# A change to a kernel

A Trainium2 kernel in Tile for eight cores. Each change is traced through the code before it is run; then its result is given, and at the end why.

## The inputs

From the reference program:

~~~python
kernel_name = 'mk_adaln_d1_jaxref_r4_f7cf9a'
~~~

The reference program's inputs, by name, type and shape, before any split over the cores:

~~~text
L0_attn_x: bfloat16 [4, 1024, 512]
L0_attn_ln1_g: bfloat16 [512]
L0_attn_ln1_b: bfloat16 [512]
L0_attn_ln2_g: bfloat16 [512]
L0_attn_ln2_b: bfloat16 [512]
L0_attn_tm_w: bfloat16 [512]
L0_attn_tm_u: bfloat16 [512]
L0_attn_tm_mu_r: bfloat16 [512]
L0_attn_tm_mu_k: bfloat16 [512]
L0_attn_tm_mu_v: bfloat16 [512]
L0_attn_tm_Wr: bfloat16 [512, 512]
L0_attn_tm_Wk: bfloat16 [512, 512]
L0_attn_tm_Wv: bfloat16 [512, 512]
L0_attn_tm_Wout: bfloat16 [512, 512]
L0_attn_cm_mu_r: bfloat16 [512]
L0_attn_cm_mu_k: bfloat16 [512]
L0_attn_cm_Wr: bfloat16 [512, 512]
L0_attn_cm_Wk: bfloat16 [512, 512]
L0_attn_cm_Wv: bfloat16 [512, 512]
L0_ffn_Wr: bfloat16 [8, 512]
L0_ffn_Wg: bfloat16 [8, 352, 512]
L0_ffn_Wu: bfloat16 [8, 352, 512]
L0_ffn_Wd: bfloat16 [8, 512, 352]
L0_ffn_Wsg: bfloat16 [704, 512]
L0_ffn_Wsu: bfloat16 [704, 512]
L0_ffn_Wsd: bfloat16 [512, 704]
L0_c: bfloat16 [4, 512]
L0_wmod: bfloat16 [512, 3072]
~~~

## The kernel

This version passes the check below. Parts that the changes do not touch are left out, as marked.

~~~python
import concourse.bass as bass
import concourse.tile as tile
from concourse import mybir
from concourse.libnrt import PhysicalAddress
from concourse.replica_groups import get_dma_mask_from_physical, logical_to_physical_core_id
BF = mybir.dt.bfloat16
F16 = mybir.dt.float16
F32 = mybir.dt.float32
I32 = mybir.dt.int32
U16 = mybir.dt.uint16
ALU = mybir.AluOpType
ACTF = mybir.ActivationFunctionType
AXX = mybir.AxisListType.X
ET = mybir.EngineType
AX = ("core_a", "core_b", "hbm")
# ... lines 16 to 22 stand in the diff
    s = {"L0_attn_x": (AB, None, None)}
    for w in TW:
        s["L0_attn_" + w] = (AB, "hbm")
    for w in ("Wg", "Wu", "Wd"):
        s["L0_ffn_" + w] = (AX, None, None)
    s["L0_ffn_Wsg"] = ("hbm", AB)
    s["L0_ffn_Wsu"] = ("hbm", AB)
    s["L0_ffn_Wsd"] = (AB, "hbm")
    return s
def kernel(tc, ins, outs):
# ... lines 33 to 36 left out
    V, S, G, PE, SP = nc.vector, nc.scalar, nc.gpsimd, nc.tensor, nc.sync
    import contextlib
    es = contextlib.ExitStack()
    with es:
        pool = lambda n, b=1: es.enter_context(tc.sbuf_pool(name=n, bufs=b))
        cp, wp, ap_, kp = pool("const"), pool("wts"), pool("act"), pool("work", 2)
        ps = es.enter_context(tc.psum_pool(name="ps", bufs=3))
        pt_cm = tc.psum_pool(name="pt", bufs=1)
        pt = pt_cm.__enter__()
        ep_cm = tc.sbuf_pool(name="early", bufs=1)
        ep = ep_cm.__enter__()
        mm = lambda: ps.tile([128, 512], F32, tag="mm", name="mm")
        ma = lambda: pt.tile([128, 512], F32, tag="ma", name="ma", bufs=2)
        tq = lambda: pt.tile([128, 1024], BF, tag="ma", name="tq", bufs=2)
        mb = lambda: pt.tile([128, 512], F32, tag="mb", name="mb", bufs=1)
        tp = lambda: pt.tile([128, 1024], BF, tag="tp", name="tp", bufs=2)
        man = contextlib.ExitStack()
        man.enter_context(tc.manual_schedule(engines={ET.PE, ET.Activation, ET.DVE, ET.Pool}))
        big = lambda i: ap_.tile([128, 4112], BF, tag=f"big{i}", name=f"big{i}")
# ... lines 56 to 58 left out
        wm = big(1)[:, 0:4096].rearrange("p (k n) -> p k n", k=4)
        wmod = ins["L0_wmod"][:, :].rearrange("(k p) n -> p k n", p=128)
        S.dma_start(out=wm[:, :, 512:1024], in_=wmod[:, :, 512:1024])
        S.dma_start(out=wm[:, :, 0:512], in_=wmod[:, :, 0:512])
        vrowA = kp.tile([6, 512], BF, tag="r2", name="vrowA")
        vrowB = kp.tile([12, 512], BF, tag="t2", name="vrowB")
        cown = kp.tile([1, 512], BF, tag="z", name="cown")
        xhr = kp.tile([2, 512], BF, tag="z", name="xhr")
        call = kp.tile([4, 512], BF, tag="t2", name="call")
# ... lines 68 to 77 left out
        for i, v in enumerate(vecA):
            SP.dma_start(out=vrowA[i:i + 1, :], in_=A(v)[:].unsqueeze(0))
# ... lines 80 to 94 left out
        G.memset(zerob[:], 0.0)
        ident = cp.tile([128, 128], BF, name="ident")
        G.memset(ident[:], 0.0)
        G.affine_select(out=ident[:], in_=ident[:], compare_op=ALU.not_equal, fill=1.0, base=0,
                        pattern=[[-1, 128]], channel_multiplier=1)
# ... lines 100 to 103 left out
        G.memset(mhalf[:], -0.5)
        onesm = cp.tile([128, 128], BF, name="onesm")
        G.memset(onesm[:], 1.0 / 512)
        mtab = cp.tile([128, 8, 5], F32, name="mtab")
        G.memset(mtab[:], 0.0)
        G.memset(mtab[:, 1:8:2, 0:1], 1.0)
        for b in range(4):
            G.memset(mtab[:, 2 * b:2 * b + 2, 1 + b:2 + b], 1.0)
# ... lines 112 to 114 left out
        for i, v in enumerate(vecB):
            SP.dma_start(out=vrowB[i:i + 1, :], in_=A(v)[:].unsqueeze(0))
# ... lines 117 to 119 left out
        onesb = cp.tile([128, 128], BF, name="onesb")
        G.memset(onesb[:], 1.0)
        tri = cp.tile([128, 128], BF, name="tri")
        G.memset(tri[:], 1.0)
        G.affine_select(out=tri[:], in_=tri[:], compare_op=ALU.is_gt, fill=0.0, base=0,
                        pattern=[[1, 128]], channel_multiplier=-1)
        io = lambda t, pat, **kw: G.iota(t, pat, allow_small_or_imprecise_dtypes=True, **kw)
        iota8 = cp.tile([128, 8], F32, name="iota8")
# ... lines 128 to 137 stand in the diff
        io(pidx[:], [[0, 1]], base=0, channel_multiplier=1)
        plo = cp.tile([128, 2], I32, name="plo")
        plof = cp.tile([128, 2], F32, name="plof")
        Qm = cp.tile([128, 128], F16, name="Qm")
        R8 = cp.tile([128, 8], F32, name="R8")
        def consts_v():
            V.tensor_scalar(plo[:, 0:1], pidx[:], 15, None, ALU.bitwise_and)
            V.tensor_scalar(plo[:, 1:2], pidx[:], 4, None, ALU.arith_shift_right)
            V.tensor_copy(plof[:], plo[:])
            V.tensor_scalar(Qm[:], it16[:].rearrange("p a b -> p (a b)"), plof[:, 0:1], None, ALU.is_equal)
            V.tensor_scalar(R8[:], iota8[:], plof[:, 1:2], None, ALU.is_equal)
# ... lines 149 to 151 left out
        src4 = wp.tile([128, 2848], BF, name="src4")
        src5 = wp.tile([128, 1536], BF, name="src5")
        dst1 = wp.tile([128, 8, 768], BF, name="dst1")
        dst2 = wp.tile([128, 8, 1024], BF, name="dst2")
        dst3 = wp.tile([128, 8, 1096], BF, name="dst3")
        dst4 = wp.tile([128, 8, 2848], BF, name="dst4")
        dst5 = wp.tile([128, 8, 1536], BF, name="dst5")
        def src_1():
            p = tp()
            for i in range(3):
                for j in range(2):
                    PE.transpose(p[:, (i * 2 + j) * 128:(i * 2 + j + 1) * 128], nat1[:, i, j * 128:(j + 1) * 128], ident[:])
            S.copy(src1[:].rearrange("p a b -> p (a b)"), p[:, 0:768])
        def src_2():
            p = tp()
            for i in range(4):
                for j in range(2):
                    PE.transpose(p[:, (i * 2 + j) * 128:(i * 2 + j + 1) * 128], nat1[:, 3 + i, j * 128:(j + 1) * 128], ident[:])
# ... lines 170 to 175 left out
        def src_3():
            p = tq()
            for i in range(2):
                for a in range(4):
                    PE.transpose(p[:, i * 352 + a * 88:i * 352 + (a + 1) * 88], natg[0:88, i, a, :], ident[0:88, 0:88])
            q = tq()
            for f, (f0, fn) in enumerate(FT):
                PE.transpose(q[0:fn, f * 128:(f + 1) * 128], natsd[:, f0:f0 + fn], ident[:])
# ... lines 184 to 199 left out
            (S.copy if eng == "S" else V.tensor_copy)(src4[:, i * 1408 + k2_ * 704:i * 1408 + (k2_ + 1) * 704], p[:, 0:704])
# ... lines 201 to 205 left out
            (S.copy if eng == "S" else V.tensor_copy)(src5[0:fn, f * 512:(f + 1) * 512], p[0:fn, 0:512])
# ... lines 207 to 266 left out
        cc_cm = tc.collective(replica_groups=GROUPS, shared_outs=[dst1[:], dst2[:], dst3[:], dst4[:], dst5[:]], sems=10)
        cc1 = cc_cm.__enter__()
        def gather(i, d, s_):
            sap = s_[:].rearrange("p a b -> p (a b)") if len(s_.shape) == 3 else s_[:]
            inc = cc1.remote_dma_broadcast_einops(d[:], sap, remote_sem=cc1.sems[i], repeat="R p f -> S p R f",
                                                  local_sem=cc1.sems[5 + i])
            cc1.wait_inc(cc1.sems[5 + i], G.remote_dma_broadcast_local_sem_inc, acquire_for_writing=[s_[:]])
# ... lines 274 to 297 left out
        def powr(dst, src, n):
            G.tensor_scalar(dst, src, EPS, None, ALU.add)
            G.tensor_tensor(dst, dst, mhalf[:, 0:n], ALU.pow)
        def rstd(st_):
            powr(st_[1][:], st_[0][:, :, 1], 2)
        def apply(st_, u, dst, src, eng):
            mv, rs = st_
            if eng == "S":
                nm = kp.tile([128, 1], F32, tag="nm", bufs=4, name="nm")
                V.scalar_tensor_tensor(nm[:], mv[:, u, 0:1], -1.0, rs[:, u:u + 1], ALU.mult, ALU.mult)
                S.activation(dst, src, ACTF.Identity, bias=nm[:], scale=rs[:, u:u + 1])
            else:
                V.tensor_scalar(dst, src, mv[:, u, 0:1], rs[:, u:u + 1], ALU.subtract, ALU.mult)
        class Halo:
            def __init__(self, src, n):
                self.src, self.n = src, n
            def sums(self):
                n = self.n
                e = kp.tile([128, 4, 4], F32, tag="he", name="he")[:, :, 0:2 * n]
                hl = kp.tile([128, 2, 4, 4], BF, tag="hl", name="hl")[:, :, :, 0:2 * n]
# ... lines 318 to 328 left out
            def stat(self):
                n = self.n
                self.m = kp.tile([128, 4], F32, tag="hm_", name="hm_")
                V.tensor_copy(self.m[:, 0:2 * n], self.p[:, 0:2 * n])
                q = kp.tile([128, 2], F32, tag="hq", name="hq")
# ... lines 334 to 337 left out
                z = kp.tile([128, 4, 2], F32, tag="hz", name="hz")
                V.tensor_sub(z[:, :, 0:n], self.src, self.m[:, 0:n].unsqueeze(1).to_broadcast([128, 4, n]))
                self.z = z
            def out(self, dst, sc_, of_):
                n, z = self.n, self.z
                V.tensor_mul(z[:, :, 0:n], z[:, :, 0:n], self.q[:, 0:n].unsqueeze(1).to_broadcast([128, 4, n]))
                V.tensor_mul(z[:, :, 0:n], z[:, :, 0:n], sc_.to_broadcast([128, 4, n]))
                V.tensor_add(dst, z[:, :, 0:n], of_.to_broadcast([128, 4, n]))
        def transposed(pz, z, u):
            for k in range(4):
                PE.transpose(pz[:, k * 256 + u * 128:k * 256 + (u + 1) * 128], z[:, k * 128:(k + 1) * 128], ident[:])
        h_sb = ap_.tile([128, 4, 512], BF, tag="h_sb", name="h_sb")
        hT = ap_.tile([128, 4, 514], BF, tag="hT", name="hT")
        xa = ap_.tile([128, 2052], BF, tag="xa", name="xa")[:, 0:2048].rearrange("p (t d) -> p t d", t=4)
        h2T = ap_.tile([128, 2052], BF, tag="h2T", name="h2T")[:].rearrange("p (k n) -> p k n", k=4)
        hraw = cp.tile([128, 4, 2], F32, name="hraw")
        zt2 = lambda: kp.tile([128, 2, 512], BF, tag="z", name="z", bufs=2)
        zt = cp.tile([128, 4, 2], F32, name="zt")
# ... lines 356 to 363 stand in the diff
            cur = [srcT[:, k, lo + soff:lo + soff + n] for k in range(4)]
            prv = [srcT[:, k, lo + soff - 1:lo + soff - 1 + n] for k in range(4)]
            def one(i, k):
                d, mu, way = dsts[i], mus[i], ways[i]
                if i == 0:
                    V.tensor_sub(dl[:, k, 0:n], cur[k], prv[k])
                if way == "G":
                    S.activation(d[:, k, lo:lo + n], dl[:, k, 0:n], ACTF.Identity, scale=vc(mu, k))
                    G.tensor_tensor(d[:, k, lo:lo + n], d[:, k, lo:lo + n], prv[k], ALU.add)
                elif way == "S":
                    S.activation(d[:, k, lo:lo + n], dl[:, k, 0:n], ACTF.Identity, scale=vc(mu, k))
                    V.tensor_add(d[:, k, lo:lo + n], d[:, k, lo:lo + n], prv[k])
                else:
                    V.scalar_tensor_tensor(d[:, k, lo:lo + n], dl[:, k, 0:n], vc(mu, k), prv[k], ALU.mult, ALU.add)
            return [[(lambda i=i, k=k: one(i, k)) for k in range(4)] for i in range(len(dsts))]
        def run(l):
            for f in l:
                f()
        def rkv_pe(g, dt):
            lo, n = (0, 257) if g == 0 else (257, 256)
            pr, pk, pv_ = mm(), mm(), ma() if g == 0 and dt in (1, 2) else mb()
            for w, p, src in ((1, pk, xk), (0, pr, xr), (2, pv_, xv)):
                for ct in range(4):
                    PE.matmul(p[:, 0:n], lhs1(w, ct, dt), src[:, ct, lo:lo + n], start=(ct == 0), stop=(ct == 3))
            return pr, pk, pv_
        def rkv_post(g, dt, ps_):
            lo, n = (0, 257) if g == 0 else (257, 256)
            pr, pk, pv_ = ps_
            ks_ = kp.tile([128, 257], BF, tag="sk", name="sk")
            S.activation(ks_[:, 0:n], pk[:, 0:n], ACTF.Sigmoid, bias=ub[:, dt:dt + 1])
            rs_ = kp.tile([128, 257], BF, tag="sr", name="sr")
            S.activation(rs_[:, 0:n], pr[:, 0:n], ACTF.Sigmoid)
            vs_ = kp.tile([128, 257], BF, tag="sv", name="sv")
            V.tensor_mul(vs_[:, 0:n], pv_[:, 0:n], ks_[:, 0:n])
            V.tensor_mul(rw[:, dt, lo:lo + n], vs_[:, 0:n], rs_[:, 0:n])
        def rkv(g, dt):
            rkv_post(g, dt, rkv_pe(g, dt))
        def wout(g):
            pp = []
            for u in range(2):
                tt = g * 2 + u
                p = ma()
                PE.matmul(p[:], ident[:], h_sb[:, tt, :], start=True, stop=False)
                for ct in range(4):
                    PE.matmul(r4(p), rw[:, ct, 1 + tt * 128:129 + tt * 128], row2(0, ct), start=False, stop=(ct == 3))
                pp.append(p)
            return pp
# ... lines 411 to 417 left out
        gb = cp.tile([128, 512], BF, name="gb")
# ... lines 419 to 422 left out
            mv_ = cp.tile([128, 16], F32, name="mvl")
# ... lines 424 to 434 left out
        def late_dg(mv_, o):
            dgs = []
            for k in range(4):
                dg = kp.tile([128, 128], BF, tag="dA", name="dg", bufs=4)
                V.tensor_scalar(dg[:], ident[:], mv_[:, o + k:o + k + 1], None, ALU.mult)
                dgs.append(dg)
            return dgs
        def late_row(dst, dgs):
            p = mm()
            for k in range(4):
                PE.matmul(p[:, k * 128:(k + 1) * 128], onesb[:], dgs[k][:], start=True, stop=True)
            S.copy(dst[:], p[:])
        k2 = ap_.tile([128, 4, 514], BF, tag="hT", name="k2")
        def s2_base(g):
            for tt in (2 * g, 2 * g + 1):
                G.tensor_tensor(xa[:, tt, :], xa[:, tt, :], ga[:], ALU.mult)
                G.tensor_tensor(xa[:, tt, :], xa[:, tt, :], x_sb[:, tt, :], ALU.add)
        def s2_k(g, dt):
            lo = g * 256
            p = mm()
            for ct in range(4):
                PE.matmul(p[:, 0:256], lhs2(2, ct, dt), xk[:, ct, lo:lo + 256], start=(ct == 0), stop=(ct == 3))
            rk = kp.tile([128, 256], BF, tag="rk", name="rk")
            S.activation(rk[:], p[:, 0:256], ACTF.Relu)
            V.tensor_mul(k2[:, dt, lo:lo + 256], rk[:], rk[:])
        def s2_r(tt):
            p = mm()
            for ct in range(4):
                PE.matmul(r4(p), xr[:, ct, tt * 128:(tt + 1) * 128], row2(1, ct), start=(ct == 0), stop=(ct == 3))
            r2 = kp.tile([128, 512], BF, tag="r2", name="r2")
            S.activation(r2[:], p[:], ACTF.Sigmoid)
            V.tensor_mul(r2[:], r2[:], ga[:])
            return r2
        def s2_v(tt, r2):
            p = mm()
            for ct in range(4):
                PE.matmul(r4(p), k2[:, ct, tt * 128:(tt + 1) * 128], row2(3, ct), start=(ct == 0), stop=(ct == 3))
            t = kp.tile([128, 512], BF, tag="t2", name="t2")
            V.tensor_mul(t[:], p[:], r2[:])
            V.tensor_add(x1[:, tt, :], t[:], xa[:, tt, :])
        rt = [dict(), dict()]
        t_ = lambda g, shape, dt_, name: ap_.tile(shape, dt_, name=f"{name}{g}")
        def r_logits(g):
            p = mm()
            for u in range(2):
                for k in range(4):
                    PE.matmul(p[:, u * 8:u * 8 + 8], hms[g][:, u * 128:(u + 1) * 128, k], wrT[:, k, :], start=(k == 0), stop=(k == 3))
            m8 = t_(g, [128, 2, 8], F32, "m8")
            ix = t_(g, [128, 2, 8], mybir.dt.uint32, "ix")
            for u in range(2):
                V.max(m8[:, u, :], p[:, u * 8:u * 8 + 8])
            for u in range(2):
                V.max_index(ix[:, u, :], m8[:, u, :], p[:, u * 8:u * 8 + 8])
            ixf = t_(g, [128, 2, 2], F32, "ixf")
            V.tensor_copy(ixf[:], ix[:, :, 0:2].rearrange("p u c -> p c u"))
            M = t_(g, [128, 2, 2, 8], BF, "M")
            V.tensor_tensor(M[:].rearrange("p c u e -> p (c u) e"), iota8[:].unsqueeze(1).to_broadcast([128, 4, 8]),
                            ixf[:].rearrange("p c u -> p (c u)").unsqueeze(2).to_broadcast([128, 4, 8]), ALU.is_equal)
            Ms = t_(g, [128, 2, 8], BF, "Ms")
# ... lines 494 to 529 stand in the diff
            rt[g].update(sl=sl, lo=lo, hi=hi)
        def r_lists(g):
            p = mm()
# ... lines 533 to 566 stand in the diff
            w = t_(g, [128, 2, 2], F32, "w")
            V.tensor_mul(w[:], e1[:, :, 0:2], sm2[:].unsqueeze(2).to_broadcast([128, 2, 2]))
            rt[g]["w"] = w
        def overflow(rr, fp):
            flag = nc.values_load(rr[0]["cnti"][0:1, 8:9], engines=[ET.PE, ET.Activation, ET.DVE], min_val=0, max_val=512,
                                  skip_runtime_bounds_check_because="a count of the 512 tokens of a core")
            with tc.If(flag > R):
                for g in range(2):
                    dense(g, rr[g], fp, (bases, x1)[g])
        def dense(g, r, fp, base):
                hm = hms[g]
                wf = fp.tile([128, 2, 8], F32, tag="wf", name="wf")
                wg = fp.tile([128, 2, 8], F32, tag="wg", name="wg")
                V.tensor_mul(wf[:], r["M"][:, 0], r["w"][:, :, 0:1].to_broadcast([128, 2, 8]))
                V.tensor_mul(wg[:], r["M"][:, 1], r["w"][:, :, 1:2].to_broadcast([128, 2, 8]))
                V.tensor_add(wf[:], wf[:], wg[:])
                acc = [kp.tile([128, 512], F32, tag="dl", name="acc") for u in range(2)]
                for u in range(2):
                    V.memset(acc[u][:], 0.0)
                for e in range(8):
                    gu = fp.tile([128, 3, 256], BF, tag="fgu", name="fgu")
                    for f, (f0, fn) in enumerate(FT):
# ... lines 589 to 593 left out
                        sl = fp.tile([128, 256], BF, tag="fsl", name="fsl")
                        S.activation(sl[0:fn, :], pg[0:fn, 0:256], ACTF.Silu)
                        V.tensor_mul(gu[0:fn, f, :], sl[0:fn, :], pu[0:fn, 0:256])
                    for u in range(2):
                        p = mm()
                        for f, (f0, fn) in enumerate(FT):
                            PE.matmul(p[:], gu[0:fn, f, u * 128:(u + 1) * 128], dst5[0:fn, e, f * 512:(f + 1) * 512], start=(f == 0), stop=(f == 2))
                        V.scalar_tensor_tensor(acc[u][:], p[:], wf[:, u, e:e + 1], acc[u][:], ALU.mult, ALU.add)
                for u in range(2):
                    V.tensor_mul(acc[u][:], acc[u][:], gb[:])
                    V.tensor_add(base[:, g * 2 + u, :], base[:, g * 2 + u, :], acc[u][:])
                V.memset(r["w"][:], 0.0)
        def shared(g):
            hm = hms[g]
            gu = w1[:, 4096:5632].rearrange("p (h f n) -> p h f n", h=2, f=3)
            def up(hh, f):
                f0, fn = FT[f]
                pp = mm()
                for j in range(2):
                    for k in range(4):
                        PE.matmul(pp[0:fn, j * 256:(j + 1) * 256], dst3[:, k * 2 + hh, j * 352 + f0:j * 352 + f0 + fn], hm[:, :, k], start=(k == 0), stop=(k == 3))
                sl = late.tile([128, 256], BF, tag="sl", name="sl", bufs=2)
                S.activation(sl[0:fn, :], pp[0:fn, 0:256], ACTF.Silu)
                V.tensor_mul(gu[0:fn, hh, f, :], sl[0:fn, :], pp[0:fn, 256:512])
            def down(u):
                tt = g * 2 + u
                p = mm()
                for hh in range(2):
                    for f, (f0, fn) in enumerate(FT):
                        PE.matmul(r4(p), gu[0:fn, hh, f, u * 128:(u + 1) * 128], dst3[0:fn, hh:8:2, 704 + f * 128:704 + (f + 1) * 128],
                                  start=(hh == 0 and f == 0), stop=(hh == 1 and f == 2))
                t = kp.tile([128, 512], BF, tag="t2", name="t2")
# ... lines 626 to 686 stand in the diff
        xsrc = lambda g: [x_sb[:, g * 2 + u, :] for u in range(2)]
        hsrc = lambda g: [h_sb[:, g * 2 + u, :] for u in range(2)]
        c_own()
        mul_a = lambda g: V.tensor_mul(hz_(g), hz_(g), a_bc[:].unsqueeze(1).to_broadcast([128, 2, 512]))
        add_s = lambda g: V.tensor_add(hz_(g), hz_(g), s_bc[:].unsqueeze(1).to_broadcast([128, 2, 512]))
        st0 = [newstat() for g in range(2)]
        for u in range(2):
            bn(st0[0], u, xsrc(0)[u])
        rstd(st0[0])
        pa = mod_row(wm[:, :, 512:1024])
        S.activation(a_bc[:], pa[:], ACTF.Identity, bias=1.0)
# ... lines 698 to 719 left out
        H0.out(hraw[:], mcol[:, 4:8].unsqueeze(2), mcol[:, 0:4].unsqueeze(2))
# ... lines 721 to 730 left out
        gather(1, dst2, src2)
        vecs_a()
        s3 = src_3()
        pz0 = tp()
        for u in range(2):
            transposed(pz0, z10[:, u], u)
# ... lines 737 to 741 left out
        evac(lambda k: hT[:, k, 2:258], pz0, g1_, b1_)
        H1.out(zt[:], vcA[:, :, 0:1], vcA[:, :, 1:2])
        V.tensor_scalar(hT[:, :, 0:2], zt[:], maskc, None, ALU.mult)
        xvr = big(1)[:].rearrange("p (a k n) -> p a k n", a=2, k=4)
        xv, rw = xvr[:, 0], xvr[:, 1]
        M3 = ("tm_mu_k", "tm_mu_r", "tm_mu_v")
        m0 = mixes((xk, xr, xv), hT, M3, 0, 257, 1, "VVG")
        src_3c(*s3)
        gather(2, dst3, src3)
        run(m0[0][0:2])
        z11 = zt2()
        for u in range(2):
            apply(st1[1], u, z11[:, u], hsrc(1)[u], "V")
        run(m0[0][2:4])
        pz1 = tp()
        for u in range(2):
            transposed(pz1, z11[:, u], u)
        run(m0[2])
        src_4(0, 0, "S")
# ... lines 761 to 779 stand in the diff
        src_5(0, "S")
        src_5(1, "S")
# ... lines 782 to 787 stand in the diff
        rstd(st2[0])
        H2 = Halo(xah[:], 1)
        H2.sums()
        src_5(2, "S")
        gather(4, dst5, src5)
        rkv(1, 1)
        H2.sums_pe()
        H2.stat()
        q12 = rkv_pe(1, 2)
        z20 = zt2()
        apply(st2[0], 1, z20[:, 1], pp0[1][:], "S")
        apply(st2[0], 0, z20[:, 0], pp0[0][:], "V")
# ... lines 800 to 821 stand in the diff
        for dt in range(4):
            s2_k(0, dt)
        s2_base(0)
        z21 = zt2()
        apply(st2[1], 1, z21[:, 1], pp1[1][:], "S")
        apply(st2[1], 0, z21[:, 0], pp1[0][:], "V")
        r20 = [s2_r(tt) for tt in (0, 1)]
# ... lines 829 to 835 stand in the diff
        late = es.enter_context(tc.sbuf_pool(name="late", bufs=1))
# ... lines 837 to 843 stand in the diff
        n1 = mixes((xk, xr), h2T, N2, 256, 256, 1, "VG")
        run(n1[0])
# ... lines 846 to 878 stand in the diff
        r_slots(0)
# ... lines 880 to 915 stand in the diff
        down_e(7, *prev)
        cc_cm.__exit__(None, None, None)
        with tc.collective(replica_groups=GROUPS, shared_outs=[land[:, :, :, :]], sems=4) as cc:
            def send(g):
                for arm in tc.SwitchCoreId([ET.Pool, ET.SP]):
                    rank = arm.logical % 8
                    dst = logical_to_physical_core_id(arm.logical - rank, arm.node_id_4)
                    pa = PhysicalAddress.from_phys(dst, node_id=arm.node_id_4)
                    if rank == 0:
                        if g == 0:
                            cc.wait_entry_barrier(synchronizes=[land[:, :, :, :]])
                        due = sum(get_dma_mask_from_physical(logical_to_physical_core_id(arm.logical + i, arm.node_id_4), dst).bit_count()
                                  for i in range(1, 8))
                        for tt in (2 * g, 2 * g + 1):
                            cc.wait_inc(cc.sems[tt], due, acquire=[land[:, tt, :, :]])
                            SP.dma_start(out=of[0, tt], in_=outT[tt])
                            SP.dma_start(out=of[1:8, tt], in_=land[1:8, tt, :, :])
                    else:
                        mask = get_dma_mask_from_physical(arm.pa.phys, dst)
                        for tt in (2 * g, 2 * g + 1):
# ... lines 936 to 945 stand in the diff
~~~

## The check

Each version is built for the chip and then run in the instruction-level simulator with its race detector on. The run must end, and the outputs must be finite and agree with the reference within bounds. A version can fail by a data race, a semaphore race, a deadlock, NaN or inf, wrong values, a read of memory that it has not written, or a refusal by the build. The simulator fills memory that was never written with NaN and refuses most reads of bytes that still belong to an earlier tile. Tile gives a tile its slot at its first write; tiles of one tag take their slots in the order in which the code first writes them, while other ready work may be reordered; a deadlock over slots is found when the kernel is built. The race detector takes semaphore waits and drains, with what follows from them, as order. Queue order serves between TensorE's matmuls and transposes, except in the row-tile case below; on another engine it does not order a compute instruction's write after an earlier compute instruction's read, whatever the distance. It also counts as data races, when nothing orders them, two engines on one PSUM bank and 32-partition quadrant, reads included; two matmuls from different row tiles of one tiling mode into one bank and quadrant; and two Pool instructions in which different Q7 cores both read or both write the same 16 partitions, the cores being counted from each operand's start partition. A wait on an engine's compute instruction covers its earlier compute instructions. Most reads of SBUF or PSUM bytes last written under another tensor's name are refused, padding included.

## Change 1, to the kernel above

~~~diff
--- before.py
+++ after.py
@@ -16,7 +16,7 @@
 AB = ("core_a", "core_b")
 EPS = 1e-5
 GROUPS = [list(range(8))]
-R = 252
+R = 126
 FT = [(0, 128), (128, 128), (256, 96)]
 TW = ("tm_Wr", "tm_Wk", "tm_Wv", "tm_Wout", "cm_Wr", "cm_Wk", "cm_Wv")
 def input_shard_spec():
@@ -128,10 +128,10 @@
         io(iota8[:], [[1, 8]], base=0, channel_multiplier=0)
         it16 = cp.tile([128, 8, 16], F16, name="it16")
         io(it16[:], [[0, 8], [1, 16]], base=0, channel_multiplier=0)
-        it128 = cp.tile([128, 128], F16, name="it128")
-        io(it128[:], [[16, 128]], base=0, channel_multiplier=0)
-        val4 = cp.tile([128, 4], F32, name="val4")
-        io(val4[:], [[512, 4]], base=0, channel_multiplier=4)
+        it64 = cp.tile([128, 64], F16, name="it64")
+        io(it64[:], [[16, 64]], base=0, channel_multiplier=0)
+        val4 = cp.tile([128, 2], F32, name="val4")
+        io(val4[:], [[512, 2]], base=0, channel_multiplier=4)
         ebase = cp.tile([128, 16], F32, name="ebase")
         G.memset(ebase[:], 2.718281828459045)
         pidx = cp.tile([128, 1], I32, name="pidx")
@@ -356,8 +356,11 @@
         xah = cp.tile([128, 4, 1], F32, name="xah")
         zh = cp.tile([128, 4, 1], F32, name="zh")
         hz_ = lambda g: h_sb[:, 2 * g:2 * g + 2, :]
-        def evac(dst, pz, sc_, of_):
+        def evac(dst, pz, sc_, of_, both=False):
             for k in range(4):
+                if both and k % 2:
+                    V.tensor_scalar(dst(k), pz[:, k * 256:(k + 1) * 256], sc_(k), of_(k), ALU.mult, ALU.add)
+                    continue
                 S.activation(dst(k), pz[:, k * 256:(k + 1) * 256], ACTF.Identity, bias=of_(k), scale=sc_(k))
         def mixes(dsts, srcT, mus, lo, n, soff, ways):
             dl = kp.tile([128, 4, 258], BF, tag="dl", name="dl")
@@ -494,36 +497,36 @@
             V.tensor_add(Ms[:], M[:, 0], M[:, 1])
             rt[g].update(m8=m8, ixf=ixf, M=M, Ms=Ms)
         def r_slots(g):
-            ms = [rt[i]["Ms"][:, u, :] for i in range(g + 1) for u in range(2)]
+            ms = rt[g]["Ms"]
             p = mm()
-            for u in range(2):
-                for i in range(2 * g + u):
-                    PE.matmul(p[:, u * 8:u * 8 + 8], onesb[:], ms[i], start=(i == 0), stop=False)
-                PE.matmul(p[:, u * 8:u * 8 + 8], tri[:], ms[2 * g + u], start=(2 * g + u == 0), stop=True)
-            if g == 1:
-                for i in range(4):
-                    PE.matmul(p[:, 16:24], onesb[:], ms[i], start=(i == 0), stop=(i == 3))
+            PE.matmul(p[:, 0:8], tri[:], ms[:, 0, :], start=True, stop=True)
+            PE.matmul(p[:, 8:16], onesb[:], ms[:, 0, :], start=True, stop=False)
+            PE.matmul(p[:, 8:16], tri[:], ms[:, 1, :], start=False, stop=True)
+            PE.matmul(p[:, 16:24], onesb[:], ms[:, 0, :], start=True, stop=False)
+            PE.matmul(p[:, 16:24], onesb[:], ms[:, 1, :], start=False, stop=True)
             sm_ = t_(g, [128, 2, 2, 8], F32, "smk")
             V.tensor_tensor(sm_[:], rt[g]["M"][:], p[:, 0:16].rearrange("p (u e) -> p u e", u=2).unsqueeze(1).to_broadcast([128, 2, 2, 8]), ALU.mult)
+            cnt = t_(g, [128, 9], F32, "cnt")
+            V.tensor_scalar(cnt[:, 0:8], p[:, 16:24], 1.0, float(R), ALU.max, ALU.min)
             pos = t_(g, [128, 4], F32, "pos")
             V.reduce_sum(pos[:], sm_[:].rearrange("p c u e -> p (c u) e"), axis=AXX)
-            if g == 1:
-                cnt = t_(g, [128, 9], F32, "cnt")
-                V.tensor_scalar(cnt[:, 0:8], p[:, 16:24], 1.0, float(R), ALU.max, ALU.min)
-                V.reduce_max(cnt[:, 8:9], p[:, 16:24], axis=AXX)
+            V.reduce_max(cnt[:, 8:9], p[:, 16:24], axis=AXX)
             ov = t_(g, [128, 4], F32, "ov")
             V.tensor_scalar(ov[:], pos[:], R - 0.5, 4096.0, ALU.is_ge, ALU.mult)
             sl = t_(g, [128, 4], F32, "sl")
-            V.scalar_tensor_tensor(sl[:], rt[g]["ixf"][:].rearrange("p c u -> p (c u)"), 256.0, pos[:], ALU.mult, ALU.add)
+            V.scalar_tensor_tensor(sl[:], rt[g]["ixf"][:].rearrange("p c u -> p (c u)"), 128.0, pos[:], ALU.mult, ALU.add)
+            rt[g]["cnt"] = cnt
+            if g == 1:
+                V.tensor_max(cnt[:], cnt[:], rt[0]["cnt"][:])
+            V.tensor_add(sl[:], sl[:], ov[:])
             if g == 1:
                 cnti = t_(g, [128, 9], I32, "cnti")
                 V.tensor_copy(cnti[:], cnt[:])
                 rt[0]["cnti"] = cnti
-            V.tensor_add(sl[:], sl[:], ov[:])
-            lo = t_(g, [128, 4], F32, "lo")
             si = t_(g, [128, 4], I32, "si")
             V.tensor_copy(si[:], sl[:])
             V.tensor_scalar(si[:], si[:], 15, None, ALU.bitwise_and)
+            lo = t_(g, [128, 4], F32, "lo")
             V.tensor_copy(lo[:], si[:])
             hi = t_(g, [128, 4], F32, "hi")
             V.tensor_sub(hi[:], sl[:], lo[:])
@@ -533,34 +536,40 @@
             for j in range(4):
                 a = kp.tile([128, 128], F16, tag="dA", name="dA", bufs=4)
                 V.tensor_scalar(a[:], it16[:].rearrange("p a b -> p (a b)"), rt[g]["lo"][:, j:j + 1], None, ALU.is_equal)
-                b = kp.tile([128, 128], F16, tag="dB", name="dB", bufs=2)
-                u = 2 * g + j % 2
-                V.tensor_scalar(b[:], it128[:], rt[g]["hi"][:, j:j + 1], val4[:, u:u + 1], ALU.is_equal, ALU.mult)
-                PE.matmul(p[:, 0:128], a[:], b[:], start=(j == 0), stop=(j == 3))
-            if g == 0:
-                idxf = cp.tile([128, 128], F32, name="idxf")
-                V.tensor_copy(idxf[:], p[:, 0:128])
-                rt[0]["idxf"] = idxf
-            else:
-                idx = cp.tile([128, 128], U16, name="idx")
-                V.tensor_add(idx[:], p[:, 0:128], rt[0]["idxf"][:])
-                rt[0]["idx"] = idx
+                b = kp.tile([128, 64], F16, tag="dB", name="dB", bufs=4)
+                V.tensor_scalar(b[:], it64[:], rt[g]["hi"][:, j:j + 1], val4[:, j % 2:j % 2 + 1], ALU.is_equal, ALU.mult)
+                PE.matmul(p[:, 0:64], a[:], b[:], start=(j == 0), stop=(j == 3))
+            idx = cp.tile([128, 64], U16, name=f"idx{g}")
+            V.tensor_copy(idx[:], p[:, 0:64])
+            rt[g]["idx"] = idx
         def r_picks(g):
+            sl = rt[g]["sl"]
             p = mm()
-            s4 = t_(g, [128, 4], F32, "s4")
-            V.tensor_scalar(s4[:], rt[g]["sl"][:], 2047.0, 4.0, ALU.min, ALU.mult)
-            rb = t_(g, [128, 4, 8], F16, "rb")
-            V.tensor_mul(rb[:], s4[:].unsqueeze(2).to_broadcast([128, 4, 8]), R8[:].unsqueeze(1).to_broadcast([128, 4, 8]))
-            PE.matmul(p[:, 0:32], Qm[:], rb[:].rearrange("p a b -> p (a b)"), start=True, stop=True)
-            pidx_ = t_(g, [128, 32], U16, "pidx")
-            V.tensor_copy(pidx_[:], p[:, 0:32])
+            ia = t_(g, [128, 4], F32, "ia")
+            V.tensor_scalar(ia[:], sl[:], 511.5, None, ALU.is_lt)
+            sb_ = t_(g, [128, 4], F32, "sb")
+            V.tensor_scalar(sb_[:], sl[:], 1023.0, -638.0, ALU.min, ALU.add)
+            q = t_(g, [128, 2, 4], F32, "pq")
+            V.scalar_tensor_tensor(q[:, 0], sl[:], -126.0, ia[:], ALU.add, ALU.mult)
+            ib = t_(g, [128, 4], F32, "ib")
+            V.tensor_scalar(ib[:], sl[:], 511.5, None, ALU.is_gt)
+            V.tensor_mul(q[:, 1], sb_[:], ib[:])
+            V.tensor_scalar(q[:], q[:], 126.0, 2.0, ALU.add, ALU.mult)
+            rb = t_(g, [128, 8, 8], F16, "rb")
+            V.tensor_mul(rb[:], q[:].rearrange("p a b -> p (a b)").unsqueeze(2).to_broadcast([128, 8, 8]), R8[:].unsqueeze(1).to_broadcast([128, 8, 8]))
+            PE.matmul(p[:, 0:64], Qm[:], rb[:].rearrange("p a b -> p (a b)"), start=True, stop=True)
+            pidx_ = t_(g, [128, 64], U16, "pidx")
+            V.tensor_copy(pidx_[:], p[:, 0:64])
             rt[g]["pidx"] = pidx_
-        def r_weights(g):
+        def r_exp(g):
             m8 = rt[g]["m8"]
             d = t_(g, [128, 2, 8], F32, "dd")
             V.tensor_sub(d[:], m8[:], m8[:, :, 0:1].to_broadcast([128, 2, 8]))
             e1 = t_(g, [128, 2, 8], F32, "e1")
             G.tensor_tensor(e1[:].rearrange("p u e -> p (u e)"), ebase[:], d[:].rearrange("p u e -> p (u e)"), ALU.pow)
+            rt[g]["e1"] = e1
+        def r_weights(g):
+            e1 = rt[g]["e1"]
             sm2 = t_(g, [128, 2], F32, "sm2")
             V.reduce_sum(sm2[:], e1[:], axis=AXX)
             V.reciprocal(sm2[:], sm2[:])
@@ -626,61 +635,60 @@
                 V.tensor_mul(t[:], p[:], gb[:])
                 V.tensor_add(bases[:, tt, :], t[:], x1[:, tt, :])
             return [(lambda hh=hh, f=f: up(hh, f)) for hh in range(2) for f in range(3)] + [(lambda u=u: down(u)) for u in range(2)]
-        def gather_e(e):
-            hg = late.tile([128, R, 4], BF, tag="hg", name="hg", bufs=3)
-            G.indirect_copy(hg[:], hall, rt[0]["idx"][:, e * 16:(e + 1) * 16], i_know_this_is_slow=True)
+        def gather_e(e2):
+            hg = late.tile([128, 2, 256, 4], BF, tag="hg", name="hg", bufs=2)
+            for g in range(2):
+                G.indirect_copy(hg[:, g, 0:255, :], hms[g], rt[g]["idx"][:, e2 * 16:(e2 + 1) * 16], i_know_this_is_slow=True)
             return hg
-        def up_e(e, hg, set_):
+        def up_e(e, hgp, set_):
             n = nc.values_load(rt[0]["cnti"][0:1, e:e + 1], engines=[ET.PE], min_val=1, max_val=R,
                                skip_runtime_bounds_check_because="clamped to 1..R by max and min")
             r0, r1 = PE.shape_register(2 * e), PE.shape_register(2 * e + 1)
-            PE.move_shape([r0, r1], [[(4, n)], [(1, n)]])
+            PE.move_shape([r0, r1], [[(4, n), (1024, 2)], [(1, n), (128, 2)]])
             ba, bb, bc = set_
+            o2 = lambda b, i: b[:, i * 256:(i + 1) * 256].rearrange("p (g n) -> p g n", g=2)[:, :, 0:R]
+            hg = hgp[:, :, (e % 2) * 128:(e % 2) * 128 + R, :]
             for j in range(2):
                 for f, (f0, fn) in enumerate(FT):
-                    o = (ba, bb)[j][:, f * R:(f + 1) * R] if f < 2 else bc[:, j * R:(j + 1) * R]
+                    o = o2((ba, bb)[j], f) if f < 2 else o2(bc, j)
                     for k in range(4):
                         PE.matmul(o.shape_from_register(r1),
                                   dst4[:, e, j * 1408 + k * 352 + f0:j * 1408 + k * 352 + f0 + 128],
-                                  hg[:, :, k].shape_from_register(r0), start=(k == 0), stop=(k == 3))
-            sl = late.tile([128, 3 * R], BF, tag="esl", name="esl", bufs=2)
-            gu = late.tile([128, 3, R], BF, tag="egu", name="egu", bufs=2)
-            guf = gu[:].rearrange("p f n -> p (f n)")
-            S.activation(sl[:, 0:2 * R], ba[:, 0:2 * R], ACTF.Silu)
-            S.activation(sl[:, 2 * R:3 * R], bc[:, 0:R], ACTF.Silu)
-            V.tensor_mul(guf[:, 0:2 * R], sl[:, 0:2 * R], bb[:, 0:2 * R])
-            V.tensor_mul(guf[:, 2 * R:3 * R], sl[:, 2 * R:3 * R], bc[:, R:2 * R])
-            return gu, r1
-        def down_e(e, gu, r1):
+                                  hg[:, :, :, k].shape_from_register(r0), start=(k == 0), stop=(k == 3))
+            sl = late.tile([128, 768], BF, tag="esl", name="esl", bufs=2)
+            gu = late.tile([128, 768], BF, tag="egu", name="egu", bufs=2)
+            S.activation(sl[:, 0:512], ba[:], ACTF.Silu)
+            S.activation(sl[:, 512:768], bc[:, 0:256], ACTF.Silu)
+            V.tensor_mul(gu[:, 0:512], sl[:, 0:512], bb[:])
+            V.tensor_mul(gu[:, 512:768], sl[:, 512:768], bc[:, 256:512])
+            return gu, r1, o2
+        def down_e(e, gu, r1, o2):
             for dt in range(4):
                 for f, (f0, fn) in enumerate(FT):
-                    PE.matmul(py[dt // 2][:, (dt % 2) * R:(dt % 2 + 1) * R].shape_from_register(r1),
+                    PE.matmul(o2(py[dt // 2], dt % 2).shape_from_register(r1),
                               dst5[:, e, f * 512 + dt * 128:f * 512 + (dt + 1) * 128],
-                              gu[:, f, :].shape_from_register(r1), start=(f == 0), stop=(f == 2))
-            ye = y[:, e * 256:e * 256 + R, :]
-            V.tensor_mul(ye[:, :, 0:2].rearrange("p n i -> p i n"), py[0][:, 0:2 * R].rearrange("p (i n) -> p i n", i=2),
-                         mcol[:, 16:18].unsqueeze(2).to_broadcast([128, 2, R]))
+                              o2(gu, f).shape_from_register(r1), start=(f == 0), stop=(f == 2))
             for i in range(2):
-                S.activation(ye[:, :, 2 + i], py[1][:, i * R:(i + 1) * R], ACTF.Identity, scale=mcol[:, 18 + i:19 + i])
-        def picks(tt):
-            ys = []
-            for c in range(2):
-                t = late.tile([128, 128, 4], BF, tag="ysel", name="ysel", bufs=6)
-                j = c * 2 + tt % 2
-                G.indirect_copy(t[:], y, rt[tt // 2]["pidx"][:, j * 8:j * 8 + 8], i_know_this_is_slow=True)
-                ys.append(t)
-            return ys
-        def combine(tt, ys):
+                V.tensor_scalar(y[:, :, 0, e * 128:e * 128 + R, i], o2(py[0], i), mcol[:, 16 + i:17 + i], None, ALU.mult)
+                S.activation(y[:, :, 1, e * 128:e * 128 + R, i], o2(py[1], i), ACTF.Identity, scale=mcol[:, 18 + i:19 + i])
+        def picks(g, grp):
+            for j in range(2):
+                G.indirect_copy(ysel[g][:, grp, j], y[:, g, j, grp * 512:(grp + 1) * 512, :],
+                                rt[g]["pidx"][:, grp * 32:(grp + 1) * 32], i_know_this_is_slow=True)
+        def combine(tt):
+            g, u = tt // 2, tt % 2
             pp = []
             for c in range(2):
                 p = mm()
+                o = (c * 2 + u) * 128
                 for k in range(4):
-                    PE.matmul(p[:, k * 128:(k + 1) * 128], ys[c][:, :, k], ident[:], start=True, stop=True)
+                    for grp in range(2):
+                        PE.matmul(p[:, k * 128:(k + 1) * 128], ysel[g][:, grp, k // 2, o:o + 128, k % 2], ident[:], start=(grp == 0), stop=(grp == 1))
                 pp.append(p)
-            w = rt[tt // 2]["w"]
+            w = rt[g]["w"]
             t = kp.tile([128, 512], F32, tag="dl", name="cmb")
-            V.scalar_tensor_tensor(t[:], pp[0][:], w[:, tt % 2, 0:1], bases[:, tt, :], ALU.mult, ALU.add)
-            V.scalar_tensor_tensor(outT[tt], pp[1][:], w[:, tt % 2, 1:2], t[:], ALU.mult, ALU.add)
+            V.scalar_tensor_tensor(t[:], pp[0][:], w[:, u, 0:1], bases[:, tt, :], ALU.mult, ALU.add)
+            V.scalar_tensor_tensor(outT[tt], pp[1][:], w[:, u, 1:2], t[:], ALU.mult, ALU.add)
         mcol = cp.tile([128, 20], F32, name="mcol")
         xrk = big(0)[:].rearrange("p (a k n) -> p a k n", a=2, k=4)
         xr, xk = xrk[:, 0], xrk[:, 1]
@@ -761,19 +769,18 @@
         evac(lambda k: hT[:, k, 258:514], pz1, g1_, b1_)
         run(m0[1])
         src_4(0, 1, "S")
-        m1 = mixes((xk, xr, xv), hT, M3, 257, 256, 1, "VVG")
+        m1 = mixes((xk, xr, xv), hT, M3, 257, 256, 1, "VGG")
         rkv(0, 0)
         src_4(1, 0, "V")
         run(m1[0][0:2])
         rkv(0, 1)
+        run(m1[0][2:4])
         src_4(1, 1, "S")
-        run(m1[0][2:4])
+        run(m1[1])
         gather(3, dst4, src4)
         rkv(0, 2)
         run(m1[2])
-        run(m1[1][0:2])
         rkv(0, 3)
-        run(m1[1][2:4])
         vecs_b()
         mvl = late_a()
         rkv(1, 0)
@@ -782,6 +789,7 @@
         pp0 = wout(0)
         wout_halo()
         dga = late_dg(mvl, 0)
+        consts_v()
         st2 = [newstat() for g in range(2)]
         for u in range(2):
             bn(st2[0], u, pp0[u][:])
@@ -800,22 +808,24 @@
         rkv_post(1, 2, q12)
         H2.out(zh[:], vcB[:, :, 0:1], vcB[:, :, 1:2])
         V.tensor_scalar(h2T[:, :, 0:1], zh[:], maskc, None, ALU.mult)
+        q13 = rkv_pe(1, 3)
         pz0 = tp()
         for u in range(2):
             transposed(pz0, z20[:, u], u)
         late_row(ga, dga)
-        q13 = rkv_pe(1, 3)
         g2_ = lambda k: vc("ln2_g", k)
         b2_ = lambda k: vc("ln2_b", k)
-        evac(lambda k: h2T[:, k, 1:257], pz0, g2_, b2_)
         rkv_post(1, 3, q13)
+        dgb = late_dg(mvl, 12)
+        evac(lambda k: h2T[:, k, 1:257], pz0, g2_, b2_, True)
+        pp1 = wout(1)
+        late_row(gb, dgb)
         for u in range(2):
             S.copy(xa[:, u, :], pp0[u][:])
         N2 = ("cm_mu_k", "cm_mu_r")
         n0 = mixes((xk, xr), h2T, N2, 0, 256, 1, "VG")
         run(n0[0])
         run(n0[1])
-        pp1 = wout(1)
         for u in range(2):
             bn(st2[1], u, pp1[u][:])
         rstd(st2[1])
@@ -829,7 +839,7 @@
         pz1 = tp()
         for u in range(2):
             transposed(pz1, z21[:, u], u)
-        evac(lambda k: h2T[:, k, 257:513], pz1, g2_, b2_)
+        evac(lambda k: h2T[:, k, 257:513], pz1, g2_, b2_, True)
         for u in range(2):
             S.copy(xa[:, 2 + u, :], pp1[u][:])
         ep_cm.__exit__(None, None, None)
@@ -837,7 +847,6 @@
         w1 = wp.tile([128, 8, 768], BF, tag="dst1", name="w1")[:].rearrange("p a b -> p (a b)")
         x1 = w1[:, 0:2048].rearrange("p (t d) -> p t d", t=4)
         hms = [w1[:, 2048 + 1024 * g:3072 + 1024 * g].rearrange("p (n k) -> p n k", k=4) for g in range(2)]
-        hall = w1[:, 2048:4096].rearrange("p (n k) -> p n k", k=4)
         land = nc.dram_tensor("land", [8, 4, 128, 512], BF)
         bases = ap_.tile([128, 4, 512], BF, tag="h_sb", name="bases")
         st3 = [newstat() for g in range(2)]
@@ -846,33 +855,29 @@
         for tt in (0, 1):
             s2_v(tt, r20[tt])
         run(n1[1])
+        for dt in range(4):
+            s2_k(1, dt)
         for u in range(2):
             bn(st3[0], u, x1[:, u, :])
         rstd(st3[0])
         s2_base(1)
-        for dt in range(4):
-            s2_k(1, dt)
+        r21 = [s2_r(tt) for tt in (2, 3)]
         z30 = zt2()
         apply(st3[0], 1, z30[:, 1], x1[:, 1, :], "S")
         apply(st3[0], 0, z30[:, 0], x1[:, 0, :], "V")
-        r21 = [s2_r(tt) for tt in (2, 3)]
-        dgb = late_dg(mvl, 12)
-        pz0 = tp()
-        for u in range(2):
-            transposed(pz0, z30[:, u], u)
         c3 = lambda k: mcol[:, 12 + k:13 + k]
         b3 = lambda k: mcol[:, 8 + k:9 + k]
-        evac(lambda k: hms[0][:, :, k], pz0, c3, b3)
         for tt in (2, 3):
             s2_v(tt, r21[tt - 2])
-        late_row(gb, dgb)
+        pz0 = tp()
+        for u in range(2):
+            transposed(pz0, z30[:, u], u)
+        evac(lambda k: hms[0][:, :, k], pz0, c3, b3)
         for u in range(2):
             bn(st3[1], u, x1[:, 2 + u, :])
         rstd(st3[1])
-        consts_v()
         sh0 = shared(0)
         r_logits(0)
-        run(sh0[0:1])
         z31 = zt2()
         apply(st3[1], 1, z31[:, 1], x1[:, 3, :], "S")
         apply(st3[1], 0, z31[:, 0], x1[:, 2, :], "V")
@@ -880,36 +885,45 @@
         pz1 = tp()
         for u in range(2):
             transposed(pz1, z31[:, u], u)
-        evac(lambda k: hms[1][:, :, k], pz1, c3, b3)
+        r_exp(0)
+        evac(lambda k: hms[1][:, :, k], pz1, c3, b3, True)
+        r_lists(0)
+        run(sh0[0:1])
+        r_logits(1)
+        r_exp(1)
         run(sh0[1:2])
-        r_lists(0)
-        r_logits(1)
+        r_slots(1)
         run(sh0[2:3])
-        r_slots(1)
-        run(sh0[3:4])
         r_lists(1)
-        hgs = [gather_e(e) for e in range(3)]
+        hgs = [gather_e(0)]
+        run(sh0[3:6])
         for g in range(2):
             r_weights(g)
             r_picks(g)
-        run(sh0[4:8])
+        run(sh0[6:8])
         overflow(rt, late)
         outA = ap_.tile([128, 2052], BF, tag="xa", name="outA")
         outT = [outA[:, t * 512:(t + 1) * 512] for t in range(4)]
-        y = wp.tile([128, 8, 1024], BF, tag="dst2", name="y")[:].rearrange("p e (n i) -> p (e n) i", i=4)
+        y = wp.tile([128, 8, 1024], BF, tag="dst2", name="y")[:].rearrange("p e n -> p (e n)").rearrange("p (g j n i) -> p g j n i", g=2, j=2, i=2)
+        ysel = [big(g)[:, 0:4096].rearrange("p (a j n i) -> p a j n i", a=2, j=2, i=2) for g in range(2)]
         pt_cm.__exit__(None, None, None)
         pb = es.enter_context(tc.psum_pool(name="pb", bufs=1))
         sets = [[mm() for i in range(3)], [pb.tile([128, 512], F32, name=f"set{i}") for i in range(3)]]
         py = [pb.tile([128, 512], F32, name=f"py{i}") for i in range(2)]
         for b in sets[0] + sets[1] + py:
             PE.matmul(b[:], zerob[:], x_sb[:, 0, :], start=True, stop=True)
-        G.memset(y.rearrange("p (e n) i -> p e n i", e=8)[:, :, R:256, :], 0.0)
+        for g in range(2):
+            for j in range(2):
+                G.memset(y[:, g, j].rearrange("p (e n) i -> p e n i", e=8)[:, :, R:128, :], 0.0)
         of = out[:, :, :].rearrange("b t d -> (b t) d").rearrange("(r t p) d -> r t p d", r=8, t=4)
         prev = None
         for e in range(8):
-            cur = up_e(e, hgs[e], sets[e % 2])
-            if e + 3 < 8:
-                hgs.append(gather_e(e + 3))
+            if e % 2 == 0 and e < 6:
+                hgs.append(gather_e(e // 2 + 1))
+            if e == 6:
+                picks(0, 0)
+                picks(1, 0)
+            cur = up_e(e, hgs[e // 2], sets[e % 2])
             if prev is not None:
                 down_e(e - 1, *prev)
             prev = cur
@@ -936,10 +950,14 @@
                             cc.remote_dma(land[rank, tt, :, :], outT[tt], remote_sem=cc.sems[tt],
                                           pid=pa.pnc, routing_id=pa.rid, dma_engine_mask=mask)
             sh1 = shared(1)
-            run(sh1)
-            ys = [picks(tt) for tt in range(4)]
-            for tt in range(4):
-                combine(tt, ys[tt])
+            picks(0, 1)
+            picks(1, 1)
+            run(sh1[0:6])
+            combine(0)
+            combine(1)
             send(0)
+            run(sh1[6:8])
+            combine(2)
+            combine(3)
             send(1)
         man.close()
~~~

### Trace

1. Hunks in order.
 - `R` goes from 252 to 126. `it128` becomes `it64`, and `val4` shrinks to 2 columns.
 - `evac` gains `both`, which sends odd k to VectorE.
 - `r_slots` works per half g with `cnt` in both halves, and `sl` uses 128 slots per expert.
 - `r_lists` makes one `idx{g}` [128,64] per half; tag `dB` goes to bufs=4.
 - `r_picks` makes 64 index columns; `r_exp` is split from `r_weights`.
 - `gather_e` takes expert pairs, tag `hg` [128,2,256,4], bufs=2. `up_e`/`down_e` use 2-D shape registers.
 - `y` becomes (g,j,n,i); `picks` and `combine` use `ysel` in tags `big0`/`big1`.
 - `m1` way letters and order change.
 - `consts_v` moves to just after `dga`.
 - `q13`, `dgb`, `pp1 = wout(1)` and `late_row(gb, dgb)` move up, with PSUM tags `ma`, `mm`, `mb` and SBUF tag `dA`.
 - `s2_k(1, dt)`, `r21`, `pz0` and the router calls are reordered.
 - The expert loop, `picks` and the tail are reordered.

2. Slot numbers. `sl` = 128·expert + pos, plus 4096 when pos ≥ 125.5. The largest legal value is 7·128+125 = 1021. `it64` holds 0, 16, …, 1008, so every legal `hi` matches one column and an overflowed one matches none. `val4` gives 512·u + 4p, at most 1020, exact in fp16, and equal to the element offset of token u·128+p in `hms[g]`. Consistent.

3. `r_picks`. For `sl` = 300: q[0] = (174+126)·2 = 600 = 2·300. q[1] = 0, then 252, which is slot 126 of expert 4, zeroed by the `R:128` memset. For `sl` = 700: group 0 gives 252 and group 1 gives (62+126)·2 = 376 = 2·188. An overflow is clamped to 1023, giving 1022, slot 127 of expert 7, zeroed as well. The indices agree with `i=2`.

4. Does `hg` leave a read column unwritten? Columns 0..254 of each half are written. `up_e` reads 0..125 or 128..253. Column 255 is never read. The register steps (4,n),(1024,2) match 256·4 = 1024 per half, and (1,n),(128,2) match `o2`.

5. Slots of `hg`. Pair 0 is written before the loop, pair 1 at e=0, pair 2 at e=2 after `up_e(1)` was issued, and pair 3 at e=4 after `up_e(3)`. Each reuse follows its readers in code order. `picks(0,0)` at e=6 reads experts 0..3, and `down_e(4)` was issued at e=5, so the writers come earlier.

6. `combine`: each 128-column group is opened with start at grp 0 and closed at grp 1 before the next k. A later start clears bits over the bank but not data, so the finished groups stay. The moves of `consts_v` read `pidx`, `it16` and `iota8`, written by Pool near the top; no trouble.

7. `dgb` early: tag `dA` has 4 buffers, all held by `dga`. Their reader `late_row(ga, dga)` stands before `dgb`. The later `dA` tiles of `r_lists` follow `late_row(gb, dgb)`. This tag is in order.

8. `wout(1)` early. `wout` does `p = ma()` twice, and `ma` is `tag="ma", ... bufs=2`. `pp0 = wout(0)` fills both slots. In between, `rkv_pe(1, …)` takes `mb()`, since `ma()` there needs g == 0. Which reads of `pp0` remain when `pp1` asks for its slots? `bn(st2[0], …)` and both `apply(st2[0], …)` stand before. But `S.copy(xa[:, u, :], pp0[u][:])` stands after `late_row(gb, dgb)` in the new text, hence after `pp1 = wout(1)`. In the old text `pp1` came after those copies and after `run(n0[1])`.

9. Can ScalarE perform those copies first? The context is `tc.manual_schedule(engines={ET.PE, ET.Activation, ET.DVE, ET.Pool})`, closed only by `man.close()` at the end, so PE and Activation keep the written order. On PE: the `wout(1)` matmul into `pp1[0]`, then the `late_row(gb)` matmuls. On Activation: the even-k `evac` activations, then `S.copy(dst[:], p[:])` of `late_row(gb)`, then the copies of `pp0`.
 - The first matmul of `wout(1)` needs the slot of `pp0[0]`, released only after `S.copy(xa[:, 0, :], pp0[0][:])`.
 - That copy stands behind the `gb` copy on Activation.
 - The `gb` copy waits for the `late_row(gb)` matmuls, which stand behind `wout(1)` on PE.
 The cycle closes. A third `ma` slot would be needed, and the tag has two. `pp1` cannot take another tag's bank either, since `wout` asks only for `ma`.

10. Is there a chance that `pp0` is released earlier? A release depends on all accessors of the tile, and the copy into `xa` is an accessor; `s2_base(0)` needs that copy's result. The left-out lines 411 to 417 can only add `ma` tiles, not free these two.

11. The remaining places, briefly. `q13` before `pz0` uses two `mm` and one `mb`; their readers in `rkv_post(1, 3, q13)` follow `late_row(ga)`, which takes the third `mm`. Three slots suffice. `late_row(gb)`'s `mm` follows `rkv_post`. `ysel` in `big0`/`big1` replaces `xrk` and `xvr`, whose printed readers (`s2_k`, `s2_r`, `wout`) all precede. In `late`, `hg` grows from 6048 to 8192 bytes while the old `ysel` of 6144 bytes goes away, so space shrinks.

12. Weighing: routing arithmetic, expert loop and combine hold on paper. The moved `wout(1)` asks for two `ma` banks whose last reads come later in the ordered ScalarE stream, behind a copy that itself needs PE to pass `wout(1)`. This depends on no data or timing and should appear when the slots are assigned at build, as a deadlock, before anything runs.

Verdict before the run: it deadlocks (chance of passing: 4 in 100).

### Result

The version deadlocked.

~~~text
concourse.bass_interp.DeadlockException: Deadlock detected!
Tile ma_941 (needed by I-942, InstMatmult from kernel.py::409) is waiting for a slot of tag 'ma' (without tag= or offset=, a tile's tag is its name) of pool 'pt' (bufs=2); all of that tag's slots are held by ma_751, ma_757.
If the tiles on a line above must be live at the same time, raise bufs= for their tag or give some of them another tag.
Core 0, ins I-943, InstMatmult from kernel.py::411 deadlocked waiting for instruction I-942, InstMatmult from kernel.py::409 to start in instruction I-943
Core 0, ins I-944, InstMatmult from kernel.py::411 deadlocked waiting for instruction I-943, InstMatmult from kernel.py::411 to start in instruction I-944
Core 0, ins I-944, InstMatmult from kernel.py::411 deadlocked waiting for instruction I-942, InstMatmult from kernel.py::409 to start in instruction I-944
Core 0, ins I-945, InstMatmult from kernel.py::411 deadlocked waiting for instruction I-944, InstMatmult from kernel.py::411 to start in instruction I-945
Core 0, ins I-948, InstMatmult from kernel.py::409 deadlocked waiting for instruction I-942, InstMatmult from kernel.py::409 to start in instruction I-948
Core 0, ins I-948, InstMatmult from kernel.py::409 deadlocked waiting for instruction I-946, InstMatmult from kernel.py::411 to start in instruction I-948
Core 0, ins I-949, InstMatmult from kernel.py::411 deadlocked waiting for instruction I-942, InstMatmult from kernels/tile_own_4
~~~

## Trying a fix

Steps 8 and 9 found it: `ma_941`, needed by I-942, is the first tile of the moved `wout(1)`; `ma_751` and `ma_757` are the two `pp0` tiles. A repair must issue their `xa` copies before `wout(1)`, keeping its early place. The message is cut off.

~~~diff
--- before.py
+++ after.py
@@ -819,8 +819,8 @@
         dgb = late_dg(mvl, 12)
         evac(lambda k: h2T[:, k, 1:257], pz0, g2_, b2_, True)
+        for u in range(2):
+            S.copy(xa[:, u, :], pp0[u][:])
         pp1 = wout(1)
         late_row(gb, dgb)
-        for u in range(2):
-            S.copy(xa[:, u, :], pp0[u][:])
         N2 = ("cm_mu_k", "cm_mu_r")
         n0 = mixes((xk, xr), h2T, N2, 0, 256, 1, "VG")
~~~

The copies now follow only `evac` and `rkv_post(1, 3, q13)` on Activation, and neither needs `wout(1)`, so both `ma` slots come free before the `gb` copy. No tile or byte is added. The build stopped before the expert loop, so the two-dimensional shape registers, the reuse of `big0` and `big1` by `ysel`, and the moved `picks` remain untried; a second fault there is the main risk. Chance of passing: 77 in 100.

The patched version passed the check.

The run confirms that the reorder clears the slot deadlock, and the patch cures it; the patched version was not run on a chip. It gives up only having the `gb` copy ahead of the `pp0` copies on Activation. "must issue their `xa` copies before `wout(1)`" is too strong: by step 9, between `wout(1)` and `late_row(gb, dgb)` would do. "follow only" is false: earlier ScalarE work, including the `ga` copy, also precedes. No run tested other hunks alone.

## Why change 1 failed

The deciding order comes from the code: `tc.manual_schedule` names PE and Activation, so each keeps its written order. Tile frees a slot only when its holder's last accessor is done. The older kernel was protected because the `pp0` copies stood before `pp1 = wout(1)`, and so waited for nothing that came behind it on PE.

On a chip. The build stops while the instructions are being ordered, so no program exists and nothing reaches a chip.

The trace in hindsight. The forecast was right, and for the right cause. Step 8 decided it by asking which reads of `pp0` remain when `pp1` wants slots; step 9 found the rest.

One number falls short. Step 9 says "A third `ma` slot would be needed". With three, `pp1[0]` would start, but `pp1[1]` would still wait on PE ahead of `late_row(gb)`. Two `pp0` and two `pp1` tiles make four.

Step 10 rested on left-out lines in saying that lines 411 to 417 "can only add `ma` tiles". The message settles that both slots were held. Step 11's list of printed readers leaves out `rkv_pe`, which reads `xk`, `xr` and `xv` and also precedes `ysel`.

To carry over. When a producer is moved earlier under a manual schedule, list every access to the older tiles whose slots it needs, and check that none waits, by itself or behind earlier work in its own engine's written order, for the moved producer or for anything queued after the producer on the producer's engine.
